# A change to a kernel

A Trainium2 kernel in raw Bass. Each change is traced through the code before it is run; then its result is given, and at the end why.

## The inputs

From the reference program:

~~~python
kernel_name = 'mk_conv_preact_d1_conv_nchw256_r2_446599'
~~~

The reference program's inputs, by name, type and shape:

~~~text
x: float32 [8, 128, 32, 32]
L0_conv_wih_d: float32 [384, 128]
L0_conv_whh_d: float32 [384, 128]
L0_conv_cw_d: float32 [128, 128, 3]
L0_conv_cb_d: float32 [128]
L0_conv_wih_u: float32 [384, 128]
L0_conv_whh_u: float32 [384, 128]
L0_conv_cw_u: float32 [128, 128, 3]
L0_conv_cb_u: float32 [128]
L0_conv_wih_l: float32 [384, 128]
L0_conv_whh_l: float32 [384, 128]
L0_conv_cw_l: float32 [128, 128, 3]
L0_conv_cb_l: float32 [128]
L0_conv_wih_r: float32 [384, 128]
L0_conv_whh_r: float32 [384, 128]
L0_conv_cw_r: float32 [128, 128, 3]
L0_conv_cb_r: float32 [128]
L0_conv_w_comb: float32 [128, 512]
L0_conv_b_comb: float32 [128]
~~~

## The kernel

This version passes the check below.

~~~python
import concourse.bass as bass
import concourse.mybir as mybir
B, C, H, W = 8, 128, 32, 32
GROUPS = 32
GROUP_C = C // GROUPS
LINE = W
STEPS = H
COLS = B * LINE
PAD = LINE + 2
SPACE = H * W
DIRS = 3
GATES = 3
TAPS = 3
DIR_BLOCKS = 2 * GATES + TAPS
BLOCKS = DIRS * DIR_BLOCKS + DIRS
SETS = 2 * DIRS + 1
EPS = 1e-5
ACT_SCALE = 512.0
W_TOP = 2.0 ** 14
LEAST_SUM = 2.0 ** -100
HI, LO = 0, 1
OUT_COLS = 512
CHUNK_ROWS = OUT_COLS // W
CHUNKS_B = SPACE // OUT_COLS
RING = 4
BATCHES = ((0, 4), (4, 7), (7, 8))
def build(nc, x_d, w_d, bias_d, out_d):
    from contextlib import ExitStack
    f32, f16, i32 = mybir.dt.float32, mybir.dt.float16, mybir.dt.int32
    ALU, ACT, AX = mybir.AluOpType, mybir.ActivationFunctionType, mybir.AxisListType
    with ExitStack() as ctx:
        def sb(name, shape, dt):
            return ctx.enter_context(nc.sbuf_tensor(name, shape, dt))
        def sem(name):
            return ctx.enter_context(nc.semaphore(name))
        def per_dir(name):
            return [sem(f"{name}_{k}") for k in range(DIRS)]
        ctx_store = [sb(f"ctx_store_{k}", [C, 2, STEPS, B, PAD], f16) for k in range(DIRS)]
        x_rows = sb("x_rows", [C, 2, H, B, W], f16)
        x_col = sb("x_col", [C, 2, B, H], f16)
        x32 = sb("x32", [C, B, H, W], f32)
        w_parts = sb("w_parts", [C, 2, BLOCKS, C], f16)
        rz = [sb(f"rz_{k}", [C, 2, COLS], f32) for k in range(DIRS)]
        npre = [sb(f"npre_{k}", [C, COLS], f32) for k in range(DIRS)]
        nval = [sb(f"nval_{k}", [C, COLS], f32) for k in range(DIRS)]
        hval = [sb(f"hval_{k}", [C, COLS], f32) for k in range(DIRS)]
        context = [sb(f"context_{k}", [C, B, PAD], f32) for k in range(DIRS)]
        h_parts = [sb(f"h_parts_{k}", [C, 2, COLS], f16) for k in range(DIRS)]
        biases = sb("biases", [C, DIRS + 1], f32)
        abs_sum = sb("abs_sum", [C, SETS], f32)
        allsum = sb("allsum", [C, SETS], f32)
        pow2 = sb("pow2", [C, SETS], f32)
        w_scale = sb("w_scale", [C, SETS], f32)
        descale = sb("descale", [C, SETS], f32)
        first_sigmoid = sb("first_sigmoid", [C, 1], f32)
        group_avg = sb("group_avg", [C, C], f32)
        stats = sb("stats", [C, B, CHUNKS_B, 6], f32)
        meanvar = sb("meanvar", [C, B, 2], f32)
        gmean = sb("gmean", [C, B], f32)
        dev = sb("dev", [C, B], f32)
        gvar = sb("gvar", [C, B], f32)
        minus_half = sb("minus_half", [C, B], f32)
        inv_std = sb("inv_std", [C, B], f32)
        x_scale = sb("x_scale", [C, B], f32)
        x_shift = sb("x_shift", [C, B], f32)
        x_norm = ctx_store[0][:].rearrange("p a t b l -> p (a t b l)")[:, 0:2 * B * SPACE] \
            .bitcast(f32).rearrange("p (b h w) -> p b h w", b=B, h=H)
        w32 = ctx_store[1][:].rearrange("p a t b l -> p (a t b l)")[:, 0:2 * BLOCKS * C] \
            .bitcast(f32).rearrange("p (n c) -> p n c", n=BLOCKS)
        magnitudes = ctx_store[2][:].rearrange("p a t b l -> p (a t b l)")[:, 0:2 * BLOCKS * C] \
            .bitcast(f32).rearrange("p (n c) -> p n c", n=BLOCKS)
        y_sb = x_rows[:].rearrange("p a h b w -> p (a h b w)").bitcast(f32) \
            .rearrange("p (n s) -> p n s", n=B * CHUNKS_B)
        def bank(name):
            return ctx.enter_context(nc.psum_tensor(name, [C, 512], f32))
        rz_bank = [bank(f"rz_bank_{k}") for k in range(DIRS)]
        n_bank = [bank(f"n_bank_{k}") for k in range(DIRS)]
        conv_bank = [bank(f"conv_bank_{i}") for i in range(2)]
        y_bank = [rz_bank[0], n_bank[0], rz_bank[1], n_bank[1]]
        w_loaded = per_dir("w_loaded")
        bias_loaded = sem("bias_loaded")
        x_loaded = [sem(f"x_loaded_{b}") for b in range(B)]
        pool_built = sem("pool_built")
        sides_zero = sem("sides_zero")
        stats_done = sem("stats_done")
        aggr_done = sem("aggr_done")
        mean_avg = sem("mean_avg")
        dve_chain = sem("dve_chain")
        spread_done = sem("spread_done")
        var_avg = sem("var_avg")
        var_eps = sem("var_eps")
        pow_done = sem("pow_done")
        x_factor = sem("x_factor")
        x_normed = sem("x_normed")
        x_normed_act = sem("x_normed_act")
        x_hi_done = sem("x_hi_done")
        x_lo_pool = sem("x_lo_pool")
        x_lo_dve = sem("x_lo_dve")
        x_col_done = sem("x_col_done")
        sum_done = sem("sum_done")
        allsum_done = sem("allsum_done")
        scale_done = sem("scale_done")
        w_scaled = sem("w_scaled")
        w_hi_done = sem("w_hi_done")
        w_lo_done = sem("w_lo_done")
        rz_ready = per_dir("rz_ready")
        n_ready = per_dir("n_ready")
        conv_ready = per_dir("conv_ready")
        sig_done = per_dir("sig_done")
        rh_done = per_dir("rh_done")
        npre_done = per_dir("npre_done")
        n_done = per_dir("n_done")
        zn_done = per_dir("zn_done")
        ctx_done = per_dir("ctx_done")
        ctx_hi_done = per_dir("ctx_hi_done")
        ctx_lo_done = per_dir("ctx_lo_done")
        h_done = per_dir("h_done")
        h_hi_done = per_dir("h_hi_done")
        h_lo_done = per_dir("h_lo_done")
        y_ready = sem("y_ready")
        x_biased = sem("x_biased")
        y_summed = sem("y_summed")
        y_stored = sem("y_stored")
        def line(k, step):
            return step if k == 0 else step * -1 + (STEPS - 1)
        def lagged(t, j, lag):
            return (j - lag) % DIRS, t + (j - lag) // DIRS
        def exists(step, last=STEPS - 1):
            return not isinstance(step, int) or 0 <= step <= last
        def is_first(step):
            return isinstance(step, int) and step == 0
        def blocks(eng, block):
            for t in (0, 1):
                for j in range(DIRS):
                    block(t, j)
            with eng.Fori(2, STEPS - 1) as t:
                for j in range(DIRS):
                    block(t, j)
            for t in (STEPS - 1, STEPS):
                for j in range(DIRS):
                    block(t, j)
        def ahead(eng, *operands):
            for x in operands:
                if isinstance(x, int):
                    continue
                if isinstance(x, bass.AP):
                    eng.lower_ap(x)
                else:
                    eng.compute_val(x)
        def context_lines(k, s, part):
            return ctx_store[k][:, part, line(k, s), :, :].rearrange("p b l -> p (b l)")
        def w_block(part, k, n):
            return w_parts[:, part, k * DIR_BLOCKS + n, :]
        def gate_scale(k):
            return descale[:, k:k + 1]
        def residual(c):
            b, part = divmod(c, CHUNKS_B)
            return x32[:, b, part * CHUNK_ROWS:(part + 1) * CHUNK_ROWS, :].rearrange("p h w -> p (h w)")
        def conv_scale(k):
            return descale[:, DIRS + k:DIRS + k + 1]
        block = ctx.enter_context(nc.Block())
        @block.sync
        def _(sp):
            for k in range(DIRS):
                lo, hi = k * DIR_BLOCKS, (k + 1) * DIR_BLOCKS if k < DIRS - 1 else BLOCKS
                sp.dma_start(w32[:, lo:hi, :], w_d[:, lo * C:hi * C].rearrange("p (n c) -> p n c", c=C)) \
                    .then_inc(w_loaded[k], 16)
            for b in range(B):
                sp.dma_start(x32[:, b, :, :], x_d[b, :, :, :]).then_inc(x_loaded[b], 16)
            sp.dma_start(biases[:], bias_d).then_inc(bias_loaded, 16)
            for c in range(B * CHUNKS_B):
                b, part = divmod(c, CHUNKS_B)
                sp.wait_ge(y_summed, c + 1)
                sp.dma_start(out_d[b, :, part * CHUNK_ROWS:(part + 1) * CHUNK_ROWS, :]
                             .rearrange("c h w -> c (h w)"), y_sb[:, c, :]) \
                    .then_inc(y_stored, 16)
            sp.wait_ge(y_stored, 16 * B * CHUNKS_B)
        @block.gpsimd
        def _(pool):
            nc.gpsimd.memset(minus_half[:], -0.5)
            nc.gpsimd.memset(group_avg[:], 1.0 / GROUP_C).then_inc(pool_built, 1)
            groups = group_avg[:].rearrange("p (g c) -> p g c", g=GROUPS)
            pool.wait_ge(pool_built, 1)
            nc.gpsimd.affine_select(out=groups, in_=groups, compare_op=ALU.is_ge, fill=0.0, base=0,
                                    pattern=[[-GROUP_C, GROUPS], [0, GROUP_C]],
                                    channel_multiplier=1).then_inc(pool_built, 1)
            pool.wait_ge(pool_built, 2)
            nc.gpsimd.affine_select(out=groups, in_=groups, compare_op=ALU.is_ge, fill=0.0,
                                    base=GROUP_C - 1, pattern=[[GROUP_C, GROUPS], [0, GROUP_C]],
                                    channel_multiplier=-1).then_inc(pool_built, 1)
            for k in range(DIRS):
                nc.gpsimd.memset(context[k][:, :, 0:PAD:PAD - 1], 0.0).then_inc(sides_zero, 1)
            pool.wait_ge(sum_done, SETS)
            nc.gpsimd.partition_all_reduce(allsum[:], abs_sum[:], C, bass.bass_isa.ReduceOp.max) \
                .then_inc(allsum_done, 1)
            def inverse_deviation(n):
                first, end = BATCHES[n]
                pool.wait_ge(var_eps, n + 1)
                nc.gpsimd.tensor_tensor(out=inv_std[:, first:end], in0=gvar[:, first:end],
                                        in1=minus_half[:, first:end], op=ALU.pow).then_inc(pow_done, 1)
            def weights_lo(s):
                _, lo, hi = WEIGHT_SETS[s]
                pool.wait_ge(w_hi_done, s + 1)
                nc.gpsimd.tensor_tensor(out=w_parts[:, LO, lo:hi, :], in0=w32[:, lo:hi, :],
                                        in1=w_parts[:, HI, lo:hi, :], op=ALU.subtract) \
                    .then_inc(w_lo_done, 1)
            def image_lo(b):
                pool.wait_ge(x_hi_done, b + 1)
                nc.gpsimd.tensor_tensor(out=x_rows[:, LO, :, b, :], in0=x_norm[:, b, :, :],
                                        in1=x_rows[:, HI, :, b, :], op=ALU.subtract).then_inc(x_lo_pool, 1)
            for s in range(4):
                weights_lo(s)
            inverse_deviation(0)
            for s in range(4, COMB_SET):
                weights_lo(s)
            inverse_deviation(1)
            image_lo(0)
            inverse_deviation(2)
            for b in range(1, POOL_IMAGES):
                image_lo(b)
            weights_lo(COMB_SET)
        @block.scalar
        def _(act):
            act.wait_ge(pool_built, 1)
            nc.scalar.activation(first_sigmoid[:], minus_half[:, 0:1], ACT.Sigmoid)
            for k in range(DIRS):
                act.wait_ge(w_loaded[k], 16)
                for n, lo, hi in WEIGHT_SETS[2 * k:2 * k + 2 if k < DIRS - 1 else SETS]:
                    nc.scalar.activation(magnitudes[:, lo:hi, :], w32[:, lo:hi, :], ACT.Abs,
                                         accum_out=abs_sum[:, n:n + 1]).then_inc(sum_done, 1)
            act.wait_ge(scale_done, 1)
            def scale_weights(s):
                n, lo, hi = WEIGHT_SETS[s]
                nc.scalar.activation(w32[:, lo:hi, :], w32[:, lo:hi, :], ACT.Copy,
                                     scale=w_scale[:, n:n + 1]).then_inc(w_scaled, 1)
            def weights_hi(s):
                _, lo, hi = WEIGHT_SETS[s]
                act.wait_ge(w_scaled, s + 1)
                nc.scalar.activation(w_parts[:, HI, lo:hi, :], w32[:, lo:hi, :], ACT.Copy) \
                    .then_inc(w_hi_done, 1)
            def normalise(b):
                act.wait_ge(x_factor, 1)
                nc.scalar.activation(x_norm[:, b, :, :], x32[:, b, :, :], ACT.Identity,
                                     bias=x_shift[:, b:b + 1], scale=x_scale[:, b:b + 1]) \
                    .then_inc(x_normed_act, 1)
            def image_hi(b):
                if b < ACT_IMAGES:
                    act.wait_ge(x_normed_act, b + 1)
                else:
                    act.wait_ge(x_normed, b - ACT_IMAGES + 1)
                nc.scalar.activation(x_rows[:, HI, :, b, :], x_norm[:, b, :, :], ACT.Copy) \
                    .then_inc(x_hi_done, 1)
            scale_weights(0)
            for s in range(COMB_SET):
                if s + 1 < COMB_SET:
                    scale_weights(s + 1)
                else:
                    normalise(0)
                weights_hi(s)
            for b in range(B):
                if b + 1 < ACT_IMAGES:
                    normalise(b + 1)
                image_hi(b)
                if b == B - 2:
                    scale_weights(COMB_SET)
            weights_hi(COMB_SET)
            act.wait_ge(bias_loaded, 16)
            act.wait_ge(x_lo_pool, POOL_IMAGES)
            act.wait_ge(x_lo_dve, B - POOL_IMAGES)
            act.wait_ge(sides_zero, DIRS)
            def column(s):
                nc.scalar.activation(x_col[:], x_rows[:, :, :, :, line(2, s)].rearrange("p a h b -> p a b h"),
                                     ACT.Copy).then_inc(x_col_done, 1)
            def gates(k, s):
                act.wait_ge(rz_ready[k], s + 1)
                nc.scalar.activation(rz[k][:].rearrange("p g c -> p (g c)"), rz_bank[k][:],
                                     ACT.Sigmoid, scale=gate_scale(k)).then_inc(sig_done[k], 1)
            def new_value(k, s):
                if is_first(s):
                    act.wait_ge(n_ready[k], 1)
                    nc.scalar.activation(nval[k][:], n_bank[k][:, 0:COLS], ACT.Tanh,
                                         scale=gate_scale(k)).then_inc(n_done[k], 1)
                else:
                    act.wait_ge(npre_done[k], s)
                    nc.scalar.activation(nval[k][:], npre[k][:], ACT.Tanh).then_inc(n_done[k], 1)
            def hidden(k, s):
                act.wait_ge(conv_ready[k], s + 1)
                nc.scalar.activation(hval[k][:], conv_bank[k % 2][:, 0:COLS], ACT.Tanh,
                                     bias=biases[:, k:k + 1], scale=conv_scale(k)).then_inc(h_done[k], 1)
            def context_hi(k, s):
                act.wait_ge(ctx_done[k], s + 1)
                nc.scalar.activation(context_lines(k, s, HI), context[k][:].rearrange("p b l -> p (b l)"),
                                     ACT.Copy, scale=ACT_SCALE).then_inc(ctx_hi_done[k], 1)
            def hidden_hi(k, s):
                act.wait_ge(h_done[k], s + 1)
                nc.scalar.activation(h_parts[k][:, HI, :], hval[k][:], ACT.Copy, scale=ACT_SCALE) \
                    .then_inc(h_hi_done[k], 1)
            def steps(t, j):
                now, nxt, before = lagged(t, j, 0), lagged(t, j, -1), lagged(t, j, 1)
                starting = is_first(t)
                if exists(now[1]):
                    ahead(act, now[1], now[1] + 1, line(*now) * (B * PAD))
                    new_value(*now)
                if exists(before[1], STEPS - 2) and not starting:
                    hidden(*before)
                if exists(nxt[1]):
                    gates(*nxt)
                if exists(now[1]):
                    context_hi(*now)
                if exists(before[1], STEPS - 2):
                    if starting:
                        hidden(*before)
                    hidden_hi(*before)
                if j == DIRS - 1 and exists(t + 1):
                    column(t + 1)
            column(0)
            gates(0, 0)
            act.wait_ge(w_lo_done, SETS)
            blocks(act, steps)
            for c in range(B * CHUNKS_B):
                nc.scalar.activation(residual(c), residual(c), ACT.Identity,
                                     bias=biases[:, DIRS:DIRS + 1]).then_inc(x_biased, 1)
        @block.vector
        def _(dve):
            chained = [0]
            def chain(instruction):
                chained[0] += 1
                instruction.then_inc(dve_chain, 1)
                dve.wait_ge(dve_chain, chained[0])
            def image_stats(b):
                dve.wait_ge(x_loaded[b], 16)
                for i in range(CHUNKS_B):
                    rows = slice(i * CHUNK_ROWS, (i + 1) * CHUNK_ROWS)
                    nc.vector.bn_stats(out=stats[:, b, i, :],
                                       in_=x32[:, b, rows, :].rearrange("p h w -> p (h w)")) \
                        .then_inc(stats_done, 1)
                dve.wait_ge(stats_done, CHUNKS_B * (b + 1))
                nc.vector.bn_aggr(out=meanvar[:, b, :], in_=stats[:, b, :, :].rearrange("p i s -> p (i s)")) \
                    .then_inc(aggr_done, 1)
            def spread(n):
                ims = slice(*BATCHES[n])
                dve.wait_ge(mean_avg, n + 1)
                chain(nc.vector.tensor_copy(gmean[:, ims], conv_bank[0][:, ims]))
                chain(nc.vector.tensor_tensor(out=dev[:, ims], in0=meanvar[:, ims, 0], in1=gmean[:, ims],
                                              op=ALU.subtract))
                chain(nc.vector.tensor_tensor(out=dev[:, ims], in0=dev[:, ims], in1=dev[:, ims], op=ALU.mult))
                nc.vector.tensor_tensor(out=dev[:, ims], in0=dev[:, ims], in1=meanvar[:, ims, 1],
                                        op=ALU.add).then_inc(spread_done, 1)
            def variance(n):
                first, end = BATCHES[n]
                dve.wait_ge(var_avg, n + 1)
                nc.vector.tensor_scalar(gvar[:, first:end], conv_bank[0][:, B + first:B + end], EPS, None,
                                        ALU.add).then_inc(var_eps, 1)
            def factor(n):
                ims = slice(*BATCHES[n])
                dve.wait_ge(pow_done, n + 1)
                chain(nc.vector.tensor_scalar(x_scale[:, ims], inv_std[:, ims], ACT_SCALE, None, ALU.mult))
            def normalise(b):
                nc.vector.tensor_scalar(x_norm[:, b, :, :].rearrange("p h w -> p (h w)"),
                                        x32[:, b, :, :].rearrange("p h w -> p (h w)"),
                                        gmean[:, b:b + 1], x_scale[:, b:b + 1],
                                        ALU.subtract, ALU.mult).then_inc(x_normed, 1)
            def x_lo(b):
                dve.wait_ge(x_hi_done, b + 1)
                nc.vector.tensor_tensor(out=x_rows[:, LO, :, b, :], in0=x_norm[:, b, :, :],
                                        in1=x_rows[:, HI, :, b, :], op=ALU.subtract).then_inc(x_lo_dve, 1)
            def weight_scales():
                dve.wait_ge(allsum_done, 1)
                chain(nc.vector.tensor_scalar(allsum[:], allsum[:], LEAST_SUM, None, ALU.max))
                chain(nc.vector.tensor_scalar(pow2[:].bitcast(i32), allsum[:].bitcast(i32), 0x7F800000, None,
                                              ALU.bitwise_and))
                chain(nc.vector.tensor_scalar(descale[:], pow2[:], 1.0 / (W_TOP * ACT_SCALE), None, ALU.mult))
                chain(nc.vector.reciprocal(w_scale[:], pow2[:]))
                nc.vector.tensor_scalar(w_scale[:], w_scale[:], W_TOP, None, ALU.mult).then_inc(scale_done, 1)
            image_stats(0)
            weight_scales()
            for b in range(1, 4):
                image_stats(b)
            spread(0)
            image_stats(4)
            variance(0)
            image_stats(5)
            factor(0)
            nc.vector.scalar_tensor_tensor(x_shift[:, 0:ACT_IMAGES], gmean[:, 0:ACT_IMAGES], -1.0,
                                           x_scale[:, 0:ACT_IMAGES], ALU.mult, ALU.mult).then_inc(x_factor, 1)
            image_stats(6)
            spread(1)
            normalise(3)
            variance(1)
            image_stats(7)
            spread(2)
            factor(1)
            normalise(4)
            variance(2)
            normalise(5)
            normalise(6)
            factor(2)
            normalise(7)
            for b in range(POOL_IMAGES, B):
                x_lo(b)
            def lines(ap):
                return ap.rearrange("p (b l) -> p b l", b=B)
            def blend(k, s):
                zh, z = rz[k][:, 0, :], rz[k][:, 1, :]
                dve.wait_ge(n_done[k], s + 1)
                if is_first(s):
                    dve.wait_ge(sig_done[k], 1)
                nc.vector.scalar_tensor_tensor(nval[k][:], z, 1.0, nval[k][:], ALU.subtract,
                                               ALU.mult).then_inc(zn_done[k], 1)
                dve.wait_ge(zn_done[k], s + 1)
                if is_first(s):
                    nc.vector.tensor_scalar(context[k][:, :, 1:1 + LINE], lines(nval[k][:]), -1.0, None,
                                            ALU.mult).then_inc(ctx_done[k], 1)
                else:
                    nc.vector.tensor_tensor(out=context[k][:, :, 1:1 + LINE], in0=lines(zh),
                                            in1=lines(nval[k][:]), op=ALU.subtract).then_inc(ctx_done[k], 1)
            def reset_hidden(k, s):
                dve.wait_ge(sig_done[k], s + 1)
                dve.wait_ge(n_ready[k], s + 1)
                nc.vector.scalar_tensor_tensor(npre[k][:], n_bank[k][:, COLS:2 * COLS], gate_scale(k),
                                               rz[k][:, 0, :], ALU.mult, ALU.mult).then_inc(rh_done[k], 1)
            def context_lo(k, s):
                dve.wait_ge(ctx_hi_done[k], s + 1)
                nc.vector.scalar_tensor_tensor(
                    context_lines(k, s, LO), context[k][:].rearrange("p b l -> p (b l)"), ACT_SCALE,
                    context_lines(k, s, HI), ALU.mult, ALU.subtract).then_inc(ctx_lo_done[k], 1)
            def tanh_argument(k, s):
                dve.wait_ge(rh_done[k], s)
                nc.vector.scalar_tensor_tensor(npre[k][:], n_bank[k][:, 0:COLS], gate_scale(k),
                                               npre[k][:], ALU.mult, ALU.add).then_inc(npre_done[k], 1)
            def hidden_lo(k, s):
                dve.wait_ge(h_hi_done[k], s + 1)
                nc.vector.scalar_tensor_tensor(h_parts[k][:, LO, :], hval[k][:], ACT_SCALE,
                                               h_parts[k][:, HI, :], ALU.mult,
                                               ALU.subtract).then_inc(h_lo_done[k], 1)
            def z_times_h(k):
                nc.vector.tensor_tensor(out=rz[k][:, 0, :], in0=rz[k][:, 1, :], in1=hval[k][:], op=ALU.mult)
            def steps(t, j):
                now, nxt, before = lagged(t, j, 0), lagged(t, j, -1), lagged(t, j, 1)
                if exists(now[1]):
                    ahead(dve, now[1] + 1, context_lines(*now, HI), context_lines(*now, LO))
                    blend(*now)
                if exists(nxt[1]) and not is_first(nxt[1]):
                    reset_hidden(*nxt)
                if exists(now[1]):
                    context_lo(*now)
                if exists(nxt[1]) and not is_first(nxt[1]):
                    tanh_argument(*nxt)
                if exists(before[1], STEPS - 2):
                    hidden_lo(*before)
                if exists(nxt[1]) and not is_first(nxt[1]):
                    z_times_h(nxt[0])
            dve.wait_ge(sides_zero, DIRS)
            blocks(dve, steps)
            for c in range(B * CHUNKS_B):
                dve.wait_ge(x_biased, c + 1)
                dve.wait_ge(y_ready, c + 1)
                nc.vector.scalar_tensor_tensor(y_sb[:, c, :], y_bank[c % RING][:],
                                               descale[:, 2 * DIRS:2 * DIRS + 1], residual(c),
                                               ALU.mult, ALU.add).then_inc(y_summed, 1)
        @block.tensor
        def _(pe):
            pe.wait_ge(pool_built, 3)
            for n, (first, end) in enumerate(BATCHES):
                pe.wait_ge(aggr_done, end)
                nc.tensor.matmul(conv_bank[0][:, first:end], group_avg[:], meanvar[:, first:end, 0],
                                 start=True, stop=True).then_inc(mean_avg, 1)
                pe.wait_ge(spread_done, n + 1)
                nc.tensor.matmul(conv_bank[0][:, B + first:B + end], group_avg[:], dev[:, first:end],
                                 start=True, stop=True).then_inc(var_avg, 1)
            def passes(out, k, n, parts, hi_or_lo, start=False, stop=False):
                last = nc.tensor.matmul(out, w_block(HI, k, n), parts(hi_or_lo), start=start,
                                        stop=stop and hi_or_lo == LO, skip_group_check=True)
                if hi_or_lo == HI:
                    last = nc.tensor.matmul(out, w_block(LO, k, n), parts(HI), start=False, stop=False,
                                            skip_group_check=True)
                return last
            def input_products(k, s):
                first = is_first(s)
                def x_parts(part):
                    store = x_col if k == 2 else x_rows[:, :, line(k, s), :, :]
                    return store[:, part, :, :].rearrange("p b l -> p (b l)")
                ahead(pe, s, x_parts(HI), x_parts(LO))
                if k == 2:
                    pe.wait_ge(x_col_done, s + 1)
                if not first:
                    pe.wait_ge(sig_done[k], s)
                for gate in range(2):
                    out = rz_bank[k][:, gate * COLS:(gate + 1) * COLS]
                    passes(out, k, gate, x_parts, HI, start=gate == 0)
                    last = passes(out, k, gate, x_parts, LO, stop=first and gate == 1)
                if first:
                    last.then_inc(rz_ready[k], 1)
                elif isinstance(s, int) and s == 1:
                    pe.wait_ge(n_done[k], 1)
                else:
                    pe.wait_ge(npre_done[k], s - 1)
                passes(n_bank[k][:, 0:COLS], k, 2, x_parts, HI, start=True)
                last = passes(n_bank[k][:, 0:COLS], k, 2, x_parts, LO, stop=first)
                if first:
                    last.then_inc(n_ready[k], 1)
            def hidden_products(k, s):
                def parts(part):
                    return h_parts[k][:, part, :]
                pe.wait_ge(h_hi_done[k], s)
                for gate in range(2):
                    passes(rz_bank[k][:, gate * COLS:(gate + 1) * COLS], k, GATES + gate, parts, HI)
                pe.wait_ge(h_lo_done[k], s)
                for gate in range(2):
                    last = passes(rz_bank[k][:, gate * COLS:(gate + 1) * COLS], k, GATES + gate, parts, LO,
                                  stop=gate == 1)
                last.then_inc(rz_ready[k], 1)
                passes(n_bank[k][:, COLS:2 * COLS], k, GATES + 2, parts, HI)
                passes(n_bank[k][:, COLS:2 * COLS], k, GATES + 2, parts, LO, stop=True) \
                    .then_inc(n_ready[k], 1)
            def convolution(k, s):
                out = conv_bank[k % 2][:, 0:COLS].rearrange("p (b l) -> p b l", b=B)
                def tap_lines(part, tap):
                    return ctx_store[k][:, part, line(k, s), :, tap:tap + LINE]
                ahead(pe, s + 1, *(tap_lines(part, tap) for part in (HI, LO) for tap in range(TAPS)))
                pe.wait_ge(ctx_hi_done[k], s + 1)
                if k == 2:
                    pe.wait_ge(h_done[0], s + 1)
                elif not is_first(s):
                    pe.wait_ge(h_done[1 if k == 1 else 2], s)
                for part in (HI, LO):
                    if part == LO:
                        pe.wait_ge(ctx_lo_done[k], s + 1)
                    for tap in range(TAPS):
                        last = passes(out, k, 2 * GATES + tap,
                                      lambda p: tap_lines(p, tap), part, start=part == HI and tap == 0, stop=tap == TAPS - 1)
                last.then_inc(conv_ready[k], 1)
            def chunk_part(c, k):
                b, part = divmod(c, CHUNKS_B)
                rows = slice(part * CHUNK_ROWS, (part + 1) * CHUNK_ROWS)
                out = y_bank[c % RING][:].rearrange("p (h w) -> p h w", h=CHUNK_ROWS)
                def ctx_part(p):
                    if k == 2:
                        cells = slice(1 + part * CHUNK_ROWS, 1 + (part + 1) * CHUNK_ROWS)
                        return ctx_store[2][:, p, :, b, cells].rearrange("p w h -> p h w")
                    return ctx_store[k][:, p, rows, b, 1:1 + LINE]
                wk = DIRS * DIR_BLOCKS + k
                nc.tensor.matmul(out, w_parts[:, HI, wk, :], ctx_part(HI), start=k == 0, stop=False,
                                 skip_group_check=True)
                nc.tensor.matmul(out, w_parts[:, LO, wk, :], ctx_part(HI), start=False, stop=False,
                                 skip_group_check=True)
                return nc.tensor.matmul(out, w_parts[:, HI, wk, :], ctx_part(LO), start=False, stop=k == DIRS - 1,
                                        skip_group_check=True)
            def steps(t, j):
                k, s = lagged(t, j, 2)
                if exists(s, STEPS - 2):
                    convolution(k, s)
                if j == 2 and isinstance(t, int) and t == STEPS - 1:
                    pe.wait_ge(w_lo_done, SETS)
                    pe.wait_ge(npre_done[0], STEPS - 1)
                    pe.wait_ge(ctx_lo_done[0], STEPS)
                    for c in (0, 1):
                        chunk_part(c, 0)
                k, s = lagged(t, j, 0)
                if exists(s) and not is_first(s):
                    hidden_products(k, s)
                k, s = lagged(t, j, -1)
                if exists(s):
                    input_products(k, s)
            pe.wait_ge(w_lo_done, COMB_SET)
            pe.wait_ge(x_lo_dve, B - POOL_IMAGES - 3)
            for _ in range(WARM_PRODUCTS):
                nc.tensor.matmul(rz_bank[2][:], w_block(HI, 0, 0),
                                 w_parts[:, HI, 0:OUT_COLS // C, :].rearrange("p n c -> p (n c)"),
                                 start=True, stop=True, skip_group_check=True)
            pe.wait_ge(x_lo_pool, POOL_IMAGES)
            pe.wait_ge(x_lo_dve, B - POOL_IMAGES)
            pe.wait_ge(var_eps, len(BATCHES))
            input_products(0, 0)
            blocks(pe, steps)
            for c in (2, 3):
                pe.wait_ge(npre_done[1], STEPS - 1)
                chunk_part(c, 0)
            pe.wait_ge(ctx_lo_done[1], STEPS)
            for c in range(RING):
                chunk_part(c, 1)
            pe.wait_ge(ctx_lo_done[2], STEPS)
            for c in range(RING):
                chunk_part(c, 2).then_inc(y_ready, 1)
            for c in range(RING, B * CHUNKS_B):
                pe.wait_ge(y_summed, c - RING + 1)
                for k in range(DIRS):
                    last = chunk_part(c, k)
                last.then_inc(y_ready, 1)
def _weight_sets():
    sets = []
    for k in range(DIRS):
        conv = k * DIR_BLOCKS + 2 * GATES
        sets += [(k, k * DIR_BLOCKS, conv), (DIRS + k, conv, (k + 1) * DIR_BLOCKS)]
    return sets + [(2 * DIRS, DIRS * DIR_BLOCKS, BLOCKS)]
WEIGHT_SETS = _weight_sets()
COMB_SET = SETS - 1
WARM_PRODUCTS = 8
ACT_IMAGES = 3
POOL_IMAGES = 3
def kernel(**inputs):
    import numpy as np
    import concourse.bacc as bacc
    from concourse.bass_utils import run_bass_kernel_spmd
    blocks = []
    for d in ("d", "u", "r"):
        blocks.append(np.asarray(inputs[f"L0_conv_wih_{d}"]).T)
        blocks.append(np.asarray(inputs[f"L0_conv_whh_{d}"]).T)
        blocks.append(np.asarray(inputs[f"L0_conv_cw_{d}"]).transpose(1, 2, 0).reshape(C, TAPS * C))
    blocks.append(np.asarray(inputs["L0_conv_w_comb"]).T.reshape(DIRS + 1, C, C)[:DIRS]
                  .transpose(1, 0, 2).reshape(C, DIRS * C))
    arrays = {
        "x": np.ascontiguousarray(inputs["x"]),
        "weights": np.ascontiguousarray(np.concatenate(blocks, axis=1)),
        "biases": np.ascontiguousarray(np.stack(
            [np.asarray(inputs[n]) for n in ("L0_conv_cb_d", "L0_conv_cb_u", "L0_conv_cb_r", "L0_conv_b_comb")],
            axis=1)),
    }
    nc = bacc.Bacc("TRN2", target_bir_lowering=False, num_devices=1)
    aps = [nc.dram_tensor(f"{n}_dram", a.shape, mybir.dt.from_np(a.dtype), kind="ExternalInput").ap()
           for n, a in arrays.items()]
    out = nc.dram_tensor("out_dram", (B, C, H, W), mybir.dt.float32, kind="ExternalOutput").ap()
    build(nc, *aps, out)
    return run_bass_kernel_spmd(nc, [{f"{n}_dram": a for n, a in arrays.items()}], core_ids=[0]).results[0]["out_dram"]
~~~

## The check

Each version is built for the chip and then run in the instruction-level simulator with its race detector on. The run must end, and the outputs must be finite and agree with the reference within bounds. A version can fail by a data race, a semaphore race, a deadlock, NaN or inf, wrong values, a read of memory that it has not written, or a refusal by the build. The simulator fills memory that was never written with NaN and refuses most reads of bytes that still belong to an earlier tile.

## Change 1, to the kernel above

~~~diff
--- before.py
+++ after.py
@@ -12,13 +12,14 @@
 GATES = 3
 TAPS = 3
 DIR_BLOCKS = 2 * GATES + TAPS
-BLOCKS = DIRS * DIR_BLOCKS + DIRS
+BLOCKS = DIRS + DIRS * DIR_BLOCKS
 SETS = 2 * DIRS + 1
 EPS = 1e-5
 ACT_SCALE = 512.0
 W_TOP = 2.0 ** 14
 LEAST_SUM = 2.0 ** -100
 HI, LO = 0, 1
+COMB = DIRS
 OUT_COLS = 512
 CHUNK_ROWS = OUT_COLS // W
 CHUNKS_B = SPACE // OUT_COLS
@@ -63,8 +64,11 @@
         inv_std = sb("inv_std", [C, B], f32)
         x_scale = sb("x_scale", [C, B], f32)
         x_shift = sb("x_shift", [C, B], f32)
-        x_norm = ctx_store[0][:].rearrange("p a t b l -> p (a t b l)")[:, 0:2 * B * SPACE] \
-            .bitcast(f32).rearrange("p (b h w) -> p b h w", b=B, h=H)
+        def two_images(k, part):
+            lines = slice(STEPS // 2, STEPS) if k == 0 else slice(0, STEPS // 2)
+            return ctx_store[k][:, part, lines, :, :].rearrange("p t b l -> p (t b l)")[:, 0:4 * SPACE] \
+                .bitcast(f32).rearrange("p (i h w) -> p i h w", i=2, h=H)
+        x_norm = [two_images(k, part)[:, i, :, :] for k in (0, 2) for part in range(2) for i in range(2)]
         w32 = ctx_store[1][:].rearrange("p a t b l -> p (a t b l)")[:, 0:2 * BLOCKS * C] \
             .bitcast(f32).rearrange("p (n c) -> p n c", n=BLOCKS)
         magnitudes = ctx_store[2][:].rearrange("p a t b l -> p (a t b l)")[:, 0:2 * BLOCKS * C] \
@@ -77,7 +81,7 @@
         n_bank = [bank(f"n_bank_{k}") for k in range(DIRS)]
         conv_bank = [bank(f"conv_bank_{i}") for i in range(2)]
         y_bank = [rz_bank[0], n_bank[0], rz_bank[1], n_bank[1]]
-        w_loaded = per_dir("w_loaded")
+        w_loaded = [sem(f"w_loaded_{k}") for k in range(DIRS + 1)]
         bias_loaded = sem("bias_loaded")
         x_loaded = [sem(f"x_loaded_{b}") for b in range(B)]
         pool_built = sem("pool_built")
@@ -96,6 +100,8 @@
         x_hi_done = sem("x_hi_done")
         x_lo_pool = sem("x_lo_pool")
         x_lo_dve = sem("x_lo_dve")
+        rest_hi_done = sem("rest_hi_done")
+        rest_lo_done = sem("rest_lo_done")
         x_col_done = sem("x_col_done")
         sum_done = sem("sum_done")
         allsum_done = sem("allsum_done")
@@ -150,7 +156,7 @@
         def context_lines(k, s, part):
             return ctx_store[k][:, part, line(k, s), :, :].rearrange("p b l -> p (b l)")
         def w_block(part, k, n):
-            return w_parts[:, part, k * DIR_BLOCKS + n, :]
+            return w_parts[:, part, DIRS + k * DIR_BLOCKS + n, :]
         def gate_scale(k):
             return descale[:, k:k + 1]
         def residual(c):
@@ -158,11 +164,17 @@
             return x32[:, b, part * CHUNK_ROWS:(part + 1) * CHUNK_ROWS, :].rearrange("p h w -> p (h w)")
         def conv_scale(k):
             return descale[:, DIRS + k:DIRS + k + 1]
+        def edge_rows(ap):
+            return ap.rearrange("p (g r) w -> p g r w", r=EDGE)[:, 0:H // EDGE:H // EDGE - 1, :, :]
+        def last_columns(ap):
+            return ap[:, EDGE:H - EDGE, W - LAST_COLS:W]
+        def rest(ap):
+            return ap[:, EDGE:H - EDGE, 0:W - LAST_COLS]
         block = ctx.enter_context(nc.Block())
         @block.sync
         def _(sp):
-            for k in range(DIRS):
-                lo, hi = k * DIR_BLOCKS, (k + 1) * DIR_BLOCKS if k < DIRS - 1 else BLOCKS
+            for k in list(range(DIRS)) + [COMB]:
+                lo, hi = (DIRS + k * DIR_BLOCKS, DIRS + (k + 1) * DIR_BLOCKS) if k != COMB else (0, DIRS)
                 sp.dma_start(w32[:, lo:hi, :], w_d[:, lo * C:hi * C].rearrange("p (n c) -> p n c", c=C)) \
                     .then_inc(w_loaded[k], 16)
             for b in range(B):
@@ -204,28 +216,34 @@
                 nc.gpsimd.tensor_tensor(out=w_parts[:, LO, lo:hi, :], in0=w32[:, lo:hi, :],
                                         in1=w_parts[:, HI, lo:hi, :], op=ALU.subtract) \
                     .then_inc(w_lo_done, 1)
-            def image_lo(b):
-                pool.wait_ge(x_hi_done, b + 1)
-                nc.gpsimd.tensor_tensor(out=x_rows[:, LO, :, b, :], in0=x_norm[:, b, :, :],
-                                        in1=x_rows[:, HI, :, b, :], op=ALU.subtract).then_inc(x_lo_pool, 1)
+            def image_lo(b, cells, hi_ready, value, done):
+                pool.wait_ge(hi_ready, value)
+                nc.gpsimd.tensor_tensor(out=cells(x_rows[:, LO, :, b, :]), in0=cells(x_norm[b]),
+                                        in1=cells(x_rows[:, HI, :, b, :]), op=ALU.subtract).then_inc(done, 1)
             for s in range(4):
                 weights_lo(s)
             inverse_deviation(0)
             for s in range(4, COMB_SET):
                 weights_lo(s)
             inverse_deviation(1)
-            image_lo(0)
-            inverse_deviation(2)
-            for b in range(1, POOL_IMAGES):
-                image_lo(b)
+            for b in range(POOL_IMAGES):
+                for cells in (edge_rows, last_columns):
+                    image_lo(b, cells, x_hi_done, b + 1, x_lo_pool)
+                if b == 0:
+                    inverse_deviation(2)
+            for b in range(B):
+                if b < WHOLE_IMAGES:
+                    image_lo(b, rest, x_hi_done, b + 1, rest_lo_done)
+                else:
+                    image_lo(b, rest, rest_hi_done, b - WHOLE_IMAGES + 1, rest_lo_done)
             weights_lo(COMB_SET)
         @block.scalar
         def _(act):
             act.wait_ge(pool_built, 1)
             nc.scalar.activation(first_sigmoid[:], minus_half[:, 0:1], ACT.Sigmoid)
-            for k in range(DIRS):
+            for k in range(DIRS + 1):
                 act.wait_ge(w_loaded[k], 16)
-                for n, lo, hi in WEIGHT_SETS[2 * k:2 * k + 2 if k < DIRS - 1 else SETS]:
+                for n, lo, hi in WEIGHT_SETS[2 * k:2 * k + 2]:
                     nc.scalar.activation(magnitudes[:, lo:hi, :], w32[:, lo:hi, :], ACT.Abs,
                                          accum_out=abs_sum[:, n:n + 1]).then_inc(sum_done, 1)
             act.wait_ge(scale_done, 1)
@@ -240,7 +258,7 @@
                     .then_inc(w_hi_done, 1)
             def normalise(b):
                 act.wait_ge(x_factor, 1)
-                nc.scalar.activation(x_norm[:, b, :, :], x32[:, b, :, :], ACT.Identity,
+                nc.scalar.activation(x_norm[b], x32[:, b, :, :], ACT.Identity,
                                      bias=x_shift[:, b:b + 1], scale=x_scale[:, b:b + 1]) \
                     .then_inc(x_normed_act, 1)
             def image_hi(b):
@@ -248,8 +266,12 @@
                     act.wait_ge(x_normed_act, b + 1)
                 else:
                     act.wait_ge(x_normed, b - ACT_IMAGES + 1)
-                nc.scalar.activation(x_rows[:, HI, :, b, :], x_norm[:, b, :, :], ACT.Copy) \
-                    .then_inc(x_hi_done, 1)
+                if b < WHOLE_IMAGES:
+                    nc.scalar.activation(x_rows[:, HI, :, b, :], x_norm[b], ACT.Copy).then_inc(x_hi_done, 1)
+                else:
+                    nc.scalar.activation(edge_rows(x_rows[:, HI, :, b, :]), edge_rows(x_norm[b]), ACT.Copy)
+                    nc.scalar.activation(last_columns(x_rows[:, HI, :, b, :]), last_columns(x_norm[b]),
+                                         ACT.Copy).then_inc(x_hi_done, 1)
             scale_weights(0)
             for s in range(COMB_SET):
                 if s + 1 < COMB_SET:
@@ -261,12 +283,9 @@
                 if b + 1 < ACT_IMAGES:
                     normalise(b + 1)
                 image_hi(b)
-                if b == B - 2:
-                    scale_weights(COMB_SET)
-            weights_hi(COMB_SET)
             act.wait_ge(bias_loaded, 16)
-            act.wait_ge(x_lo_pool, POOL_IMAGES)
-            act.wait_ge(x_lo_dve, B - POOL_IMAGES)
+            act.wait_ge(x_lo_pool, 2 * POOL_IMAGES)
+            act.wait_ge(x_lo_dve, 2 * (B - POOL_IMAGES))
             act.wait_ge(sides_zero, DIRS)
             def column(s):
                 nc.scalar.activation(x_col[:], x_rows[:, :, :, :, line(2, s)].rearrange("p a h b -> p a b h"),
@@ -312,10 +331,14 @@
                         hidden(*before)
                     hidden_hi(*before)
                 if j == DIRS - 1 and exists(t + 1):
+                    if isinstance(t, int) and t == 1:
+                        act.wait_ge(w_lo_done, SETS)
+                        act.wait_ge(rest_lo_done, B)
                     column(t + 1)
             column(0)
+            scale_weights(COMB_SET)
+            weights_hi(COMB_SET)
             gates(0, 0)
-            act.wait_ge(w_lo_done, SETS)
             blocks(act, steps)
             for c in range(B * CHUNKS_B):
                 nc.scalar.activation(residual(c), residual(c), ACT.Identity,
@@ -356,14 +379,16 @@
                 dve.wait_ge(pow_done, n + 1)
                 chain(nc.vector.tensor_scalar(x_scale[:, ims], inv_std[:, ims], ACT_SCALE, None, ALU.mult))
             def normalise(b):
-                nc.vector.tensor_scalar(x_norm[:, b, :, :].rearrange("p h w -> p (h w)"),
+                nc.vector.tensor_scalar(x_norm[b].rearrange("p h w -> p (h w)"),
                                         x32[:, b, :, :].rearrange("p h w -> p (h w)"),
                                         gmean[:, b:b + 1], x_scale[:, b:b + 1],
                                         ALU.subtract, ALU.mult).then_inc(x_normed, 1)
             def x_lo(b):
                 dve.wait_ge(x_hi_done, b + 1)
-                nc.vector.tensor_tensor(out=x_rows[:, LO, :, b, :], in0=x_norm[:, b, :, :],
-                                        in1=x_rows[:, HI, :, b, :], op=ALU.subtract).then_inc(x_lo_dve, 1)
+                for cells in (edge_rows, last_columns):
+                    nc.vector.tensor_tensor(out=cells(x_rows[:, LO, :, b, :]), in0=cells(x_norm[b]),
+                                            in1=cells(x_rows[:, HI, :, b, :]),
+                                            op=ALU.subtract).then_inc(x_lo_dve, 1)
             def weight_scales():
                 dve.wait_ge(allsum_done, 1)
                 chain(nc.vector.tensor_scalar(allsum[:], allsum[:], LEAST_SUM, None, ALU.max))
@@ -398,6 +423,8 @@
             normalise(7)
             for b in range(POOL_IMAGES, B):
                 x_lo(b)
+            for b in range(WHOLE_IMAGES, B):
+                nc.vector.tensor_copy(rest(x_rows[:, HI, :, b, :]), rest(x_norm[b])).then_inc(rest_hi_done, 1)
             def lines(ap):
                 return ap.rearrange("p (b l) -> p b l", b=B)
             def blend(k, s):
@@ -539,12 +566,11 @@
                         cells = slice(1 + part * CHUNK_ROWS, 1 + (part + 1) * CHUNK_ROWS)
                         return ctx_store[2][:, p, :, b, cells].rearrange("p w h -> p h w")
                     return ctx_store[k][:, p, rows, b, 1:1 + LINE]
-                wk = DIRS * DIR_BLOCKS + k
-                nc.tensor.matmul(out, w_parts[:, HI, wk, :], ctx_part(HI), start=k == 0, stop=False,
+                nc.tensor.matmul(out, w_parts[:, HI, k, :], ctx_part(HI), start=k == 0, stop=False,
                                  skip_group_check=True)
-                nc.tensor.matmul(out, w_parts[:, LO, wk, :], ctx_part(HI), start=False, stop=False,
+                nc.tensor.matmul(out, w_parts[:, LO, k, :], ctx_part(HI), start=False, stop=False,
                                  skip_group_check=True)
-                return nc.tensor.matmul(out, w_parts[:, HI, wk, :], ctx_part(LO), start=False, stop=k == DIRS - 1,
+                return nc.tensor.matmul(out, w_parts[:, HI, k, :], ctx_part(LO), start=False, stop=k == DIRS - 1,
                                         skip_group_check=True)
             def steps(t, j):
                 k, s = lagged(t, j, 2)
@@ -559,17 +585,19 @@
                 k, s = lagged(t, j, 0)
                 if exists(s) and not is_first(s):
                     hidden_products(k, s)
+                if isinstance(t, int) and (t, j) == (1, 2):
+                    pe.wait_ge(rest_lo_done, B)
                 k, s = lagged(t, j, -1)
                 if exists(s):
                     input_products(k, s)
             pe.wait_ge(w_lo_done, COMB_SET)
-            pe.wait_ge(x_lo_dve, B - POOL_IMAGES - 3)
+            pe.wait_ge(x_lo_dve, 2)
             for _ in range(WARM_PRODUCTS):
                 nc.tensor.matmul(rz_bank[2][:], w_block(HI, 0, 0),
-                                 w_parts[:, HI, 0:OUT_COLS // C, :].rearrange("p n c -> p (n c)"),
+                                 w_parts[:, HI, DIRS:DIRS + OUT_COLS // C, :].rearrange("p n c -> p (n c)"),
                                  start=True, stop=True, skip_group_check=True)
-            pe.wait_ge(x_lo_pool, POOL_IMAGES)
-            pe.wait_ge(x_lo_dve, B - POOL_IMAGES)
+            pe.wait_ge(x_lo_pool, 2 * POOL_IMAGES)
+            pe.wait_ge(x_lo_dve, 2 * (B - POOL_IMAGES))
             pe.wait_ge(var_eps, len(BATCHES))
             input_products(0, 0)
             blocks(pe, steps)
@@ -590,25 +618,28 @@
 def _weight_sets():
     sets = []
     for k in range(DIRS):
-        conv = k * DIR_BLOCKS + 2 * GATES
-        sets += [(k, k * DIR_BLOCKS, conv), (DIRS + k, conv, (k + 1) * DIR_BLOCKS)]
-    return sets + [(2 * DIRS, DIRS * DIR_BLOCKS, BLOCKS)]
+        first = DIRS + k * DIR_BLOCKS
+        conv = first + 2 * GATES
+        sets += [(k, first, conv), (DIRS + k, conv, first + DIR_BLOCKS)]
+    return sets + [(2 * DIRS, 0, DIRS)]
 WEIGHT_SETS = _weight_sets()
 COMB_SET = SETS - 1
 WARM_PRODUCTS = 8
+EDGE = 4
+LAST_COLS = 2
+WHOLE_IMAGES = 6
 ACT_IMAGES = 3
 POOL_IMAGES = 3
 def kernel(**inputs):
     import numpy as np
     import concourse.bacc as bacc
     from concourse.bass_utils import run_bass_kernel_spmd
-    blocks = []
+    blocks = [np.asarray(inputs["L0_conv_w_comb"]).T.reshape(DIRS + 1, C, C)[:DIRS]
+              .transpose(1, 0, 2).reshape(C, DIRS * C)]
     for d in ("d", "u", "r"):
         blocks.append(np.asarray(inputs[f"L0_conv_wih_{d}"]).T)
         blocks.append(np.asarray(inputs[f"L0_conv_whh_{d}"]).T)
         blocks.append(np.asarray(inputs[f"L0_conv_cw_{d}"]).transpose(1, 2, 0).reshape(C, TAPS * C))
-    blocks.append(np.asarray(inputs["L0_conv_w_comb"]).T.reshape(DIRS + 1, C, C)[:DIRS]
-                  .transpose(1, 0, 2).reshape(C, DIRS * C))
     arrays = {
         "x": np.ascontiguousarray(inputs["x"]),
         "weights": np.ascontiguousarray(np.concatenate(blocks, axis=1)),
~~~

### Trace

1. The hunks, in order.
 - Constants: `COMB = DIRS`; BLOCKS stays 30.
 - `x_norm` becomes a list of 8 views, in the upper half of `ctx_store[0]` lines and the lower half of `ctx_store[2]` lines, both parts.
 - Semaphores: a fourth `w_loaded`, plus `rest_hi_done` and `rest_lo_done`.
 - `w_block` shifts by DIRS; the comb blocks move to 0..2 in `w32`, `w_parts`, the DMAs, the sets and the host packing.
 - Cell selectors `edge_rows`, `last_columns`, `rest`.
 - Pool: `image_lo` by cells, with rest passes before `weights_lo(COMB_SET)`.
 - ACT: images 6 and 7 written by edge and last columns only; comb scaling after `column(0)`; the `w_lo_done` wait moves to (t=1, j=2), beside a `rest_lo_done` wait.
 - DVE: `x_lo` in two pieces, then two rest copies.
 - PE: `rest_lo_done` wait at (1,2), new counts, moved warm-up operand, comb index `k`.

2. Layout of `x_norm`. A line is 8*34 = 272 f16 elements, a part 8704. Lines 16..31 start at 4352; 4096 elements are taken, ending at 8448, inside the part. Lines 0..15 give 0..4096 of 4352. Start bytes 8704 and 26112 are multiples of 4, so the fp32 view is aligned. Images 0..3 are in `ctx_store[0]`, images 4..7 in `ctx_store[2]`. Shapes and merges are contiguous.

3. Do `magnitudes` collide with images 4 and 5? They cover elements 0..7680 of `ctx_store[2]`, part 0. ACT writes them with `sum_done`; Pool waits `sum_done` 7, then raises `allsum_done`; DVE waits it in `weight_scales()` before any `normalise(b)`. Ordered.

4. `w32` occupies elements 0..7680 of `ctx_store[1]`, part HI, which reaches into line 28 (7616..7888). Direction 1 writes line 31 at s=0, 30 at s=1, 29 at s=2 and 28 at s=3. Lines 31 and 30 are the only ones ACT writes before its moved wait `act.wait_ge(w_lo_done, SETS)` at (1,2), and neither touches `w32`. LO lines lie in the other part. The comb blocks are lines 0..2, written at s≥29.

5. When do contexts overwrite `x_norm`? Direction 0 reaches line 16 at s=16; direction 2 reaches line 15 at s=16. ACT has then passed `rest_lo_done` 8, Pool's last read. ACT also waited `x_lo_pool` 6 and `x_lo_dve` 10. DVE's LO writes follow `ctx_hi_done`, so they inherit that order. The DVE rest copies reach Pool by `rest_hi_done` and so are included too.

6. Which cells are ready for early readers? `edge_rows` splits 32 rows into 8 groups of 4 and takes groups 0 and 7: rows 0..3 and 28..31. `last_columns` is rows 4..27, columns 30 and 31. `rest` is rows 4..27, columns 0..29. The three cover each image once.
 `column(0)` reads column 31, `column(1)` at (0,2) column 30, and `column(2)` at (1,2) column 29, after the rest wait.
 PE reads row s and row 31-s. Up to (1,1) it issues s≤1 for directions 0 and 1, then s=1 for direction 2; at (1,2), after `pe.wait_ge(rest_lo_done, B)`, it begins s=2. A middle step such as s=16 is well beyond.

7. Writers of HI cells. For images 0..5, ACT writes all before `x_hi_done`. For images 6 and 7, ACT writes edges without an increment, then last columns with one. Can `x_hi_done` arrive before the edge activation is finished? ScalarE is a strict FIFO queue, as the Trainium skill's PSUM page says; but issue order alone would not settle completion. In this kernel Pool's unmarked `memset(minus_half)` is followed by a marked one, and ACT reads `minus_half` after `pool_built` 1, so the check credits a later increment on one compute engine with earlier work there. The same form applies here.
 DVE's rest copies read `x_norm[6]` and `x_norm[7]`, which DVE itself wrote; the preceding `x_lo(7)` waited `x_hi_done` 8, and ACT had waited `x_normed` 5. That closes the same-engine read.

8. Pool's counts. Images 0..2 give 2 each: `x_lo_pool` 6. DVE gives 5*2 = 10. Rest passes 0..5 wait `x_hi_done` b+1; 6 and 7 wait `rest_hi_done` 1 and 2; total 8. Each semaphore has one incrementing engine.

9. Can concurrent strided accesses be taken for overlap? Column 31 reads run beside Pool writes in columns 0..29 of the same rows. The bytes are disjoint. The earlier version already had Pool and DVE write interleaved images in `x_rows` at once, so interleaving as such is accepted.

10. Deadlock. Pool: after `inverse_deviation(1)`, image 0 needs `x_hi_done` 1, from ACT after `x_factor`, which needs only batch 0. Then `inverse_deviation(2)`. DVE's `factor(2)` needs `pow_done` 3, and variance 2 precedes it. Rest passes need ACT's 8 increments and DVE's 2, none of which wait on rest. ACT raises `w_hi_done` 7 after `column(0)`; Pool's last job then follows. At (1,2) the new waits of ACT and PE are only on Pool, which waits on neither by then.

11. Operand rules. Edge views have three free dimensions (2, 4, 32). An existing ACT call already takes three in `column`. For the tensor-tensor form the Trainium skill gives three 3-D patterns, with partitions held apart, so three free dimensions fit. DVE's fp32 to fp16 copy is SBUF to SBUF. All inputs start at partition 0. Semaphores rise from 81 to 84, of the 256 on the core, of which some are reserved.

12. Weights. Comb host columns are 0..383; direction k starts at block 3+9k. Sets are (3,9), (9,12), up to (24,30), then (0,3). DMA k=3 loads 0..3, ACT takes `WEIGHT_SETS[6:8]`, one set; `sum_done` reaches 7. Warm-up reads blocks 3..6, ready after `w_lo_done` 6. `chunk_part` uses block k, after `w_lo_done` 7.

13. `y_sb` over `x_rows` at the end: Pool's rest work precedes PE's rest wait, PE precedes `y_ready`, and DVE waits that. Ordered.

14. Weighing. No fault emerges. The riskiest access is the early `column(0)`/`column(1)` read with rest cells still unwritten; `LAST_COLS = 2` and the wait before `column(2)` close it. Smaller doubts are the unmarked edge activation and the 3-D edge operands. The forecast is a pass.

Verdict before the run: it passes the check (chance of passing: 88 in 100).

### Result

The version passed the check.

## Why change 1 passed

A near version read memory that it had not written, or went out of bounds:

~~~text
RuntimeError: Attempt to read data for sbuf tensor w_parts (id: 12) accessed memory that's partially uninitialized
~~~

From that version to this one:

~~~diff
--- before.py
+++ after.py
@@ -595,5 +595,5 @@
             for _ in range(WARM_PRODUCTS):
                 nc.tensor.matmul(rz_bank[2][:], w_block(HI, 0, 0),
-                                 w_parts[:, HI, 0:OUT_COLS // C, :].rearrange("p n c -> p (n c)"),
+                                 w_parts[:, HI, DIRS:DIRS + OUT_COLS // C, :].rearrange("p n c -> p (n c)"),
                                  start=True, stop=True, skip_group_check=True)
             pe.wait_ge(x_lo_pool, 2 * POOL_IMAGES)
~~~

The most exposed place is the PE warm-up. The change moves the comb blocks from the end of `w_parts` to blocks 0..2 and, by `scale_weights(COMB_SET)` and `weights_hi(COMB_SET)` after `column(0)`, writes them later. The warm-up runs behind `pe.wait_ge(w_lo_done, COMB_SET)`, a count of 6. `weights_lo(s)` waits `w_hi_done` s + 1, so 6 vouches for sets 0..5, blocks 3..29, and not for set 6, `(2 * DIRS, 0, DIRS)`.

`w_parts[:, HI, DIRS:DIRS + OUT_COLS // C, :]` reads blocks 3..6, all in set 0 (blocks 3..8), which that wait covers. The near version kept `0:OUT_COLS // C`, blocks 0..3: block 3 written, 0..2 not yet. That fits "partially uninitialized" on `w_parts`; the message names the tensor, and the differing line points to this read. In the kernel before the change blocks 0..3 belonged to set 0, so the same slice was covered.

The rule, that a wait covers only the sets it counts, comes from the code; the refusal of unwritten bytes is the simulator's. The image cells hold likewise: rows 0..3 and 28..31 and columns 30 and 31 are ready before `column(0)`, and the rest is waited for before `column(2)`.

The trace in hindsight. The forecast was right. Step 12 decided the place that the near version breaks: "Warm-up reads blocks 3..6, ready after `w_lo_done` 6". Recounted, `OUT_COLS // C` is 4, so blocks 3, 4, 5 and 6; sets 0..5 cover 3..29. Step 14 ranked the early column reads as riskier; step 6 closes those, since columns 31 and 30 are ready early and column 29 is read after the rest wait. One detail of step 12 is false: it lists the sets as running "up to (24,30)", but direction 2 starts at block 21, so its sets are (21,27) and (27,30); the forecast does not rest on it. The pass settles, for the checker, the doubts about the unmarked edge activation (step 7), the interleaved cells (step 9) and the edge operands (step 11). Step 7 rested on the checker crediting a later increment on one engine; a chip was not run.

To carry over. When a change renumbers blocks of a shared buffer and delays the writing of some, recheck every literal slice of that buffer, warm-up reads included, against the exact sets that its preceding wait counts.
